# Store queues, residual and x-split schedule, and the ending's TensorE sequence in the fused adapter and stream-mixing kernel

A Trainium2 kernel in raw Bass, reviewed for correctness before it was run.

## The reference

~~~python
import numpy as np
import jax
import jax.numpy as jnp
def _softmax(x, axis=-1):
    return jax.nn.softmax(x, axis=axis)
def _gelu(x):
    return jax.nn.gelu(x, approximate=True)
def _silu(x):
    return jax.nn.silu(x)
def _sigmoid(x):
    return jax.nn.sigmoid(x)
def _layernorm(x, axis=-1, eps=1e-05):
    m = jnp.mean(x, axis=axis, keepdims=True)
    v = jnp.var(x, axis=axis, keepdims=True)
    return (x - m) / jnp.sqrt(v + eps)
def _scatter_add(tgt, idx, src, axis=0):
    return tgt.at[idx].add(src)
def _segment_sum(src, seg, n):
    return jax.ops.segment_sum(src, seg, n)
kernel_name = 'mk_adaln_ffn_d1_seqx_r2_eceb5f'
def setup_inputs(seed: int=0):
    np.random.seed(seed)
    _w = jnp.asarray
    def _rec_inputs():
        import jax
        import jax.numpy as jnp
        _rk = jax.random.key(seed)
        x = -0.000125 + 0.9999 * jax.random.normal(jax.random.fold_in(_rk, 1), (8, 512, 2048), jnp.float32)
        _lenS = 512 - jax.random.randint(jax.random.fold_in(_rk, 7), (8,), 0, max(1, 512 // 4) + 1, jnp.int32)
        _lenS2 = 512 - jax.random.randint(jax.random.fold_in(_rk, 8), (8,), 0, max(1, 512 // 4) + 1, jnp.int32)
        itok_B_3_7 = jax.random.randint(jax.random.fold_in(_rk, 11), (8,), 3, 8, jnp.int32)
        return (x, itok_B_3_7)
    x, itok_B_3_7 = _rec_inputs()
    def _L0_cond_setup():
        import jax, jax.numpy as jnp
        import numpy as np
        MAX_LORAS, OUT, IN = (8, 2048, 2048)
        B, S = (4, 1024)
        key = jax.random.key(seed)
        k1, k2, k3 = jax.random.split(key, 3)
        x = jax.random.normal(k1, (B, S, IN), dtype=jnp.float32)
        weight = jax.random.normal(k2, (MAX_LORAS, OUT, IN), dtype=jnp.float32) * 0.02
        adapter_ids = jax.random.randint(k3, (B,), 0, MAX_LORAS, dtype=jnp.int32)
        return {'x': x, 'weight': weight, 'adapter_ids': adapter_ids}
    _L0_cond_all = _L0_cond_setup()
    _L0_cond_in = {k: v for k, v in _L0_cond_all.items() if k in ('weight',)}
    del _L0_cond_all
    def _L0_ffn_setup():
        import jax, jax.numpy as jnp
        import numpy as np
        N_STREAMS = 4
        DIM = 512
        SINKHORN_ITERS = 50
        SINKHORN_TAU = 0.1
        RMS_EPS = 1.1920929e-07
        def sinkhorn_log(logits, num_iters=SINKHORN_ITERS, tau=SINKHORN_TAU):
            Z = logits / tau
            u0 = jnp.zeros(Z.shape[:-1], Z.dtype)
            v0 = jnp.zeros_like(u0)
            def step(carry, _):
                u, v = carry
                u = -jax.nn.logsumexp(Z + v[..., None, :], axis=-1)
                v = -jax.nn.logsumexp(Z + u[..., :, None], axis=-2)
                return ((u, v), None)
            (u, v), _ = jax.lax.scan(step, (u0, v0), None, length=num_iters)
            return jnp.exp(Z + u[..., :, None] + v[..., None, :])
        key = jax.random.key(seed)
        ks = jax.random.split(key, 6)
        B, T = (4, 1024)
        n, C = (N_STREAMS, DIM)
        wd = n * C
        x = jax.random.normal(ks[0], (B, T, wd), dtype=jnp.float32)
        W_res = 0.01 * jax.random.normal(ks[1], (n * n, wd), dtype=jnp.float32)
        W_pre = 0.01 * jax.random.normal(ks[2], (n, wd), dtype=jnp.float32)
        W_post = 0.01 * jax.random.normal(ks[3], (n, wd), dtype=jnp.float32)
        H_res_base = jnp.full((n, n), -0.5, dtype=jnp.float32)
        H_res_base = H_res_base.at[jnp.arange(n), jnp.arange(n)].set(0.0)
        H_pre_base = jnp.zeros((n,), dtype=jnp.float32).at[0].set(1.0)
        H_post_base = jnp.zeros((n,), dtype=jnp.float32)
        gate = jnp.array([5.0], dtype=jnp.float32)
        W_branch = 1.0 / np.sqrt(C) * jax.random.normal(ks[4], (C, C), dtype=jnp.float32)
        return {'x': x, 'W_res': W_res, 'W_pre': W_pre, 'W_post': W_post, 'H_res_base': H_res_base, 'H_pre_base': H_pre_base, 'H_post_base': H_post_base, 'gate': gate, 'W_branch': W_branch}
    _L0_ffn_all = _L0_ffn_setup()
    _L0_ffn_in = {k: v for k, v in _L0_ffn_all.items() if k in ('W_res', 'W_pre', 'W_post', 'H_res_base', 'H_pre_base', 'H_post_base', 'gate', 'W_branch')}
    del _L0_ffn_all
    return {'x': x, 'itok_B_3_7': itok_B_3_7, 'L0_cond_weight': _L0_cond_in['weight'], 'L0_ffn_W_res': _L0_ffn_in['W_res'], 'L0_ffn_W_pre': _L0_ffn_in['W_pre'], 'L0_ffn_W_post': _L0_ffn_in['W_post'], 'L0_ffn_H_res_base': _L0_ffn_in['H_res_base'], 'L0_ffn_H_pre_base': _L0_ffn_in['H_pre_base'], 'L0_ffn_H_post_base': _L0_ffn_in['H_post_base'], 'L0_ffn_gate': _L0_ffn_in['gate'], 'L0_ffn_W_branch': _L0_ffn_in['W_branch']}
def reference(x, itok_B_3_7, L0_cond_weight, L0_ffn_W_res, L0_ffn_W_pre, L0_ffn_W_post, L0_ffn_H_res_base, L0_ffn_H_pre_base, L0_ffn_H_post_base, L0_ffn_gate, L0_ffn_W_branch):
    import jax
    import jax.numpy as jnp
    def _L0_cond_ref(x, weight, adapter_ids):
        import jax, jax.numpy as jnp
        import numpy as np
        MAX_LORAS, OUT, IN = (8, 2048, 2048)
        B, S = (4, 1024)
        w = weight[adapter_ids]
        return jnp.einsum('bsi,boi->bso', x, w)
    def _L0_ffn_ref(x, W_res, W_pre, W_post, H_res_base, H_pre_base, H_post_base, gate, W_branch):
        import jax, jax.numpy as jnp
        import numpy as np
        N_STREAMS = 4
        DIM = 512
        SINKHORN_ITERS = 50
        SINKHORN_TAU = 0.1
        RMS_EPS = 1.1920929e-07
        def sinkhorn_log(logits, num_iters=SINKHORN_ITERS, tau=SINKHORN_TAU):
            Z = logits / tau
            u0 = jnp.zeros(Z.shape[:-1], Z.dtype)
            v0 = jnp.zeros_like(u0)
            def step(carry, _):
                u, v = carry
                u = -jax.nn.logsumexp(Z + v[..., None, :], axis=-1)
                v = -jax.nn.logsumexp(Z + u[..., :, None], axis=-2)
                return ((u, v), None)
            (u, v), _ = jax.lax.scan(step, (u0, v0), None, length=num_iters)
            return jnp.exp(Z + u[..., :, None] + v[..., None, :])
        B, T, nC = x.shape
        n = N_STREAMS
        C = nC // n
        x_norm = x * jax.lax.rsqrt(jnp.mean(x * x, axis=-1, keepdims=True) + RMS_EPS)
        H_res_logits = (x_norm @ W_res.T).reshape(B, T, n, n) + H_res_base
        H_pre_logits = x_norm @ W_pre.T + H_pre_base
        H_post_logits = x_norm @ W_post.T + H_post_base
        H_res = sinkhorn_log(H_res_logits)
        H_pre = jax.nn.softmax(H_pre_logits, axis=-1)
        H_post = jax.nn.softmax(H_post_logits, axis=-1)
        g = jax.nn.sigmoid(gate)[0]
        I = jnp.eye(n, dtype=H_res.dtype)
        H_res = (1.0 - g) * I + g * H_res
        x_streams = x.reshape(B, T, n, C)
        x_pre = jnp.einsum('btnc,btn->btc', x_streams, H_pre)
        y = x_pre @ W_branch
        x_mixed = jnp.einsum('btij,btjc->btic', H_res, x_streams)
        y_distributed = jnp.einsum('btc,btn->btnc', y, H_post)
        return (x_mixed + y_distributed).reshape(B, T, nC)
    x = x + _L0_ffn_ref(_L0_cond_ref(x, L0_cond_weight, itok_B_3_7), L0_ffn_W_res, L0_ffn_W_pre, L0_ffn_W_post, L0_ffn_H_res_base, L0_ffn_H_pre_base, L0_ffn_H_post_base, L0_ffn_gate, L0_ffn_W_branch)
    return x
_drawn_inputs = setup_inputs
def setup_inputs(seed=0):
    import zlib
    import numpy as np
    out = dict(_drawn_inputs(seed))
    spreads = {'L0_ffn_H_post_base': (0.0, 0.8)}
    factors = {}
    for name, (base, spread) in spreads.items():
        noise = np.random.default_rng([zlib.crc32(name.encode()), seed]).standard_normal(out[name].shape)
        drawn = base * np.exp(spread * noise) if base else spread * noise
        out[name] = jnp.asarray(drawn.astype(out[name].dtype))
    for name, factor in factors.items():
        out[name] = (out[name] * factor).astype(out[name].dtype)
    return out
~~~

## The kernel before

This version passed the check below.

Parts that the change does not touch are left out, as marked.

~~~python
from contextlib import ExitStack
import numpy as np
import concourse.bass as bass
from concourse import mybir
F32 = mybir.dt.float32
F32R = mybir.dt.float32r
I32 = mybir.dt.int32
ACT = mybir.ActivationFunctionType
ALU = mybir.AluOpType
AX = mybir.AxisListType.X
P = 128
BATCHES, TOKENS, DIM = 8, 512, 2048
ADAPTERS = 8
STREAMS = 4
C = DIM // STREAMS
TILES = TOKENS // P
CHUNKS = DIM // P
UNIT_CHUNKS = 2
PASS_UNITS = CHUNKS // UNIT_CHUNKS
UNITS = STREAMS * PASS_UNITS
LO_SLOTS = 4
HI_SLOTS = 4
AHEAD = 2
NRES = STREAMS * STREAMS
NLOGIT = NRES + 2 * STREAMS
GATE = NLOGIT
MIX_PAIRS = TILES * 2
OUT_SLOTS = 4
RMS_EPS = 1.1920929e-07
TAU = 0.1
BLOCKS = 2
FAST = 24
FIRST_X = 3
CONSTANTS_AT = 6
WARM_UP = 40
TURN_AT = {True: (0, 1, 2, 3), False: (1, 5, 8, 11)}
PROJECT_AT = {True: (1, 2, 3, 4), False: (4, 8, 11, 15)}
SPLIT_AT = {True: (0, 0, 1, 1), False: (1, 3, 4, 6)}
GATHER_AT = 5
RMS_AT = 0
STATS_AT = 3
BLOCK_AT = (3, 12)
PAIRS = FAST * 6
PAIRS_AT = {4: 21, 5: 21, 6: 21, 7: 21, 8: 10, 9: 17, 10: 21, 11: 12,
            13: 12, 14: 19, 15: 22, 16: 19, 17: 10, 18: 22, 19: 19, 20: 21}
FINAL_AT = 21
PRE_AT = (8, 13, 17, 21)
PRE_T_AT = (10, 15, 19, 23)
PRE_SPLIT_AT = (11, 16, 20, 24)
Y_AT = (13, 18, 22, 25)
SPREAD_AT = (14, 14, 19, 19, 25, 27, 28, 29)
MIX_TERMS = STREAMS
MIX_AT = {21: 1, 22: 3, 23: 3, 24: 3, 25: 3, 26: 3, 27: 2, 28: 2, 29: 3, 30: 2, 31: 3, 33: 1, 34: 3}
MIX_AT_LAST = {21: 1, 22: 3, 23: 3, 24: 3, 25: 3, 26: 3, 27: 3, 28: 3, 29: 3, 30: 4, 31: 3}
assert sum(PAIRS_AT.values()) == BLOCKS * PAIRS
assert sum(MIX_AT.values()) == sum(MIX_AT_LAST.values()) == MIX_PAIRS * MIX_TERMS
def mix_plan(last):
    terms, plan = 0, {}
    for U, count in (MIX_AT_LAST if last else MIX_AT).items():
        plan[U] = [divmod(k, MIX_TERMS) for k in range(terms, terms + count)]
        terms += count
    return plan
def stores_at(last):
    return {q: U for U, steps in mix_plan(last).items() for q, j in steps if j == MIX_TERMS - 1}
ASKS, DONES = 9, 10
GROUPS, GROUP = 4, P // 4
END_PLANES = TILES * GROUPS
ROWMAX, LOG, SUM, COLMAX, A, B, INV = range(7)
def build(nc, xt, xn, wt, ids, wall, base, wb, out):
    ctx = ExitStack()
    with ctx:
        def sb(name, shape, dt=F32):
            return ctx.enter_context(nc.sbuf_tensor(name, shape, dt))
        def ps(name, shape):
            return ctx.enter_context(nc.psum_tensor(name, shape, F32))
        def sem(name):
            return ctx.enter_context(nc.semaphore(name))
        def raw_and_low(name, shape):
            place = nc.sbuf_base
            raw = sb(name + "_raw", shape)
            assert nc.sbuf_base - place == int(np.prod(shape[1:])) * 4
            return raw, nc.alloc_sbuf_tensor_at(name + "_lo", shape, F32R, offset=place)
        x_hi = sb("x_hi", [P, CHUNKS, TOKENS], F32R)
        grouped = nc.alloc_sbuf_tensor_at("grouped", [P, GROUPS, TILES, C], F32,
                                          offset=nc.sbuf_base - CHUNKS * TOKENS * 4)
        x_raw, x_lo = raw_and_low("x", [P, CHUNKS, TOKENS])
# ... lines 87 to 154 left out
        mix_block_ready, block_mixed = sem("mix_block_ready"), sem("block_mixed")
        out_ready = sem("out_ready")
        step = sem("step")
        mixed = sem("mixed")
        y_spread = sem("y_spread")
        stored_last = sem("stored_last")
        residual_in = [sem(f"residual_in{i}") for i in range(OUT_SLOTS)]
        stored = [sem(f"stored{i}") for i in range(OUT_SLOTS)]
        block = ctx.enter_context(nc.Block())
        def wait_unit(eng, b, unit):
            n, u = divmod(unit, PASS_UNITS)
            if isinstance(b, int) and b * UNITS + unit < 0:
                return
            if u < PASS_UNITS - 1:
                eng.wait_ge(unit_done, (b * STREAMS + n) * (PASS_UNITS - 1) + u + 1)
            else:
                eng.wait_ge(acc_done, (b * STREAMS + n + 1) * TILES)
        def turned_jobs(plan, n, at):
            return [k for k, when in enumerate(plan[n == 0]) if when == at]
        def batches(eng, body, ending):
            for b in range(BATCHES):
                body(b, b % 2, b > 0)
            ending()
        @block.sync
        def _(sp):
            def index(value):
                return value if isinstance(value, int) else sp.snap(value)
            def adapter_of(b):
                return sp.value_load(ids[0:1, bass.ds(b, 1)], min_val=0, max_val=ADAPTERS - 1)
            def load_weights(adapter, b, unit):
                slot = unit % LO_SLOTS
                place = index(adapter * UNITS + unit % UNITS)
                wait_unit(sp, b, unit - LO_SLOTS)
                sp.dma_start(w_raw[:, slot, :, :],
                             wt[bass.ds(place, 1), :, :]
                             .rearrange("a p (k c) -> (a p) k c", k=UNIT_CHUNKS)
                             ).then_inc(w_in[slot], 16)
            def load_x(b, u):
                place = index(b * PASS_UNITS + u)
                wait_unit(sp, b - 1, 3 * PASS_UNITS + u)
                sp.dma_start(x_raw[:, 2 * u:2 * u + 2, :],
                             xt[bass.ds(place, 1), :, :]
                             .rearrange("a p (k s) -> (a p) k s", k=UNIT_CHUNKS)
                             ).then_inc(x_in[u], 16)
            def load_last_residual(q):
                wait_unit(sp, BATCHES - 1, 3 * PASS_UNITS + q)
                (t, h), half = divmod(q, 2), 2 * GROUP
                for i in range(STREAMS):
                    p, s = divmod(i, 2)
                    sp.dma_start(end_out[i * GROUP:(i + 1) * GROUP, 2 * q:2 * q + 2, :],
                                 xn[(BATCHES - 1) * MIX_PAIRS + 2 * t + p,
                                    h * half:(h + 1) * half, s * C:(s + 1) * C]
                                 .rearrange("(e k) c -> k e c", e=2)).then_inc(x_in[q], 16)
            def group_cond(j):
                if j == STREAMS - 1:
                    sp.wait_ge(cond_ready, BATCHES * STREAMS * TILES)
                for g in range(GROUPS):
                    sp.dma_start(grouped[j * GROUP:(j + 1) * GROUP, g, :, :],
                                 cond[g * GROUP:(g + 1) * GROUP, 1, j, :, :]
                                 ).then_inc(cond_grouped, 16)
            def store_planes(t, first, number):
                rows_of = slice(first * GROUP, (first + number) * GROUP)
                planes = slice(t * GROUPS + first, t * GROUPS + first + number)
                sp.wait_ge(out_ready, t * GROUPS + first + number)
                for i in range(STREAMS):
                    p, s = divmod(i, 2)
                    sp.dma_start(out[(BATCHES - 1) * MIX_PAIRS + 2 * t + p, rows_of,
                                     s * C:(s + 1) * C].rearrange("(g k) c -> k g c", g=number),
                                 end_out[i * GROUP:(i + 1) * GROUP, planes, :]
                                 ).then_inc(stored_last, 16)
            def ending():
                store(BATCHES - 2, MIX_PAIRS - 1)
                load_last_residual(MIX_PAIRS - 1)
                sp.wait_ge(acc_done, BATCHES * STREAMS * TILES)
                for j in range(STREAMS):
                    group_cond(j)
                for t in range(TILES - 1):
                    store_planes(t, 0, GROUPS)
                store_planes(TILES - 1, 0, GROUPS // 2)
                store_planes(TILES - 1, GROUPS // 2, GROUPS // 2)
            def rows(t, place):
                return t[bass.ds(place, 1), :, :].rearrange("a p (s c) -> (a p) s c", s=2)
            def store(c, q):
                sp.wait_ge(mixed, 1 + c * MIX_PAIRS + q + 1)
                sp.dma_start(rows(out, c * MIX_PAIRS + q), piece[:, q % OUT_SLOTS, :, :]
                             ).then_inc(stored[q % OUT_SLOTS], 16)
            def body(b, parity, end):
                last = isinstance(b, int) and b == BATCHES - 1
                adapter = adapter_of(b)
                if not end:
                    for u in range(PASS_UNITS):
                        load_x(b, u)
                        if u < AHEAD + 2:
                            load_weights(adapter, b, u)
                        if u == 0:
                            sp.dma_start(base_sb[:], base.to_broadcast([P, NLOGIT + 1])
                                         ).then_inc(base_in, 16)
                    sp.dma_start(wall_raw, wall).then_inc(wall_in, 16)
                    sp.dma_start(wb_raw, wb).then_inc(wb_in, 16)
                else:
                    load_x(b, PASS_UNITS - 1)
                for U in range(UNITS):
                    unit = U + AHEAD + 1
                    if unit < UNITS and (end or U > 0):
                        load_weights(adapter, b, unit)
                    if not last:
                        if unit == UNITS - 1:
                            following = adapter_of(b + 1)
                        if unit >= UNITS:
                            load_weights(following, b, unit)
                    for q in range(MIX_PAIRS):
                        if b > 1 and stores_at(False)[q] + 1 == U + UNITS:
                            store(b - 2, q)
                        if end and stores_at(last)[q] + 1 == U:
                            store(b - 1, q)
                    if not last and U > 3 * PASS_UNITS:
                        load_x(b + 1, U - 3 * PASS_UNITS - 1)
                    if last and U > 3 * PASS_UNITS:
                        load_last_residual(U - 3 * PASS_UNITS - 1)
            batches(sp, body, ending)
            for slot in range(OUT_SLOTS):
                sp.wait_ge(stored[slot], (BATCHES - 1) * 2 * 16)
            sp.wait_ge(stored_last, (TILES + 1) * STREAMS * 16)
        @block.gpsimd
        def _(pool):
            nc.gpsimd.memset(ident[:], 0.0).then_inc(ident_zero, 1)
            pool.wait_ge(ident_zero, 1)
            nc.gpsimd.affine_select(out=ident[:], in_=ident[:], compare_op=ALU.not_equal,
                                    fill=1.0, base=0, pattern=[[-1, P]],
                                    channel_multiplier=1).then_inc(ident_ready, 1)
            def add_residual(c, q):
                place, slot = c * MIX_PAIRS + q, q % OUT_SLOTS
                pool.wait_ge(y_spread, (place + 1) * 2)
                nc.gpsimd.dma_start(piece[:, slot, :, :], xn[bass.ds(place, 1), :, :]
                                    .rearrange("a p (s c) -> (a p) s c", s=2),
                                    accum_op=ALU.add).then_inc(residual_in[slot], 16)
            for c in range(BATCHES - 1):
                for q in range(MIX_PAIRS):
                    add_residual(c, q)
        @block.scalar
        def _(act):
            nc.scalar.preload_act_table_set("natural_log_exp_and_others")
            def w_high(b, unit):
                act.wait_ge(w_in[unit % LO_SLOTS],
                            (b * (UNITS // LO_SLOTS) + unit // LO_SLOTS + 1) * 16)
                wait_unit(act, b, unit - HI_SLOTS)
                nc.scalar.activation(w_hi[:, unit % HI_SLOTS, :, :],
                                     w_raw[:, unit % LO_SLOTS, :, :], ACT.Copy
                                     ).then_inc(w_hi_ready, 1)
            def x_high(b, u):
                act.wait_ge(x_in[u], (b + 1) * 16)
                ks = slice(2 * u, 2 * u + 2)
                nc.scalar.activation(x_hi[:, ks, :], x_raw[:, ks, :], ACT.Copy
                                     ).then_inc(x_hi_ready, 1)
            def evacuate(b, parity, n, t):
                done = (b * STREAMS + n) * TILES + t + 1
                act.wait_ge(acc_done, done)
                if n == 0 and t == 0 and not (isinstance(b, int) and b == 0):
                    act.wait_ge(stats_read, b)
                if n == 0 and not (isinstance(b, int) and b < 2):
                    act.wait_ge(mixed, 1 + (b - 1) * MIX_PAIRS)
                nc.scalar.activation(cond[:, parity, n, t, :], acc[t][:], ACT.Copy
                                     ).then_inc(cond_ready, 1)
# ... lines 318 to 325 left out
            def ending():
# ... lines 327 to 360 left out
                for k in range(C // P):
# ... lines 362 to 366 left out
                    nc.scalar.activation((cond_t, xpre_t)[k % 2][:, 0, :],
                                         (turn_ps, y_ps[0])[k % 2][:], ACT.Copy
                                         ).then_inc(cond_hi_ready, 1)
                    if k == 1:
# ... lines 371 to 377 left out
                answer_log_step(asks, 0)
                act.wait_ge(mixed, 1 + c * MIX_PAIRS)
                weigh_streams(0)
                for t in range(TILES):
                    if t + 1 < TILES:
                        weigh_streams(t + 1)
                    split_pre(t)
                    if t == 0:
                        for slot in range(OUT_SLOTS):
                            act.wait_ge(stored[slot], (BATCHES - 1) * 2 * 16)
                    if t > 0:
                        copy_y(t - 1)
                copy_y(TILES - 1)
                answer_log_step(asks, 1)
                for t in range(TILES):
                    spread_post(t)
                for n in range(END_PLANES):
                    copy_base(n)
            def split_turned(job):
                act.wait_ge(turn_done, job + 1)
                if not (isinstance(job, int) and job == 0):
                    act.wait_ge(project_done, job)
                nc.scalar.activation(cond_t[:, 0, :], turn_ps[:], ACT.Copy
                                     ).then_inc(cond_hi_ready, 1)
            def answer(asked, o, i, func, scale=1.0):
                act.wait_ge(act_ask, asked)
                nc.scalar.activation(o, i, func, scale=scale).then_inc(act_done, 1)
            def copy_logits(b):
                act.wait_ge(project_done, b * STREAMS * TILES)
                nc.scalar.activation(xpre[0:2 * NLOGIT, :], logit_ps[0:2 * NLOGIT, :],
                                     ACT.Copy).then_inc(logit_copied, 1)
# ... lines 409 to 416 left out
            def answer_log_step(asks, k):
                ask = asks + (3 if k == 0 else 6)
                if k > 0:
                    answer(ask, vec[:, LOG, :], vec[:, SUM, :], ACT.Ln)
# ... lines 421 to 424 left out
            def spread_y(c, q):
                slot, (t, p) = q % OUT_SLOTS, divmod(q, 2)
                act.wait_ge(y_ready, c * TILES + t + 1)
                act.wait_ge(stored[slot], (c * MIX_PAIRS + q) // OUT_SLOTS * 16)
                for s in range(2):
                    nc.scalar.activation(piece[:, slot, s, :], y_ps[t % 2][:], ACT.Copy,
                                         scale=logit[:, t, NRES + STREAMS + 2 * p + s:][:, 0:1]
                                         ).then_inc(y_spread, 1)
            def body(b, parity, end):
                last = isinstance(b, int) and b == BATCHES - 1
                if not end:
                    for u in range(FIRST_X):
                        x_high(b, u)
                        if u < AHEAD:
                            w_high(b, u)
                asks, dones = (b - 1) * ASKS, (b - 1) * DONES
                for U in range(UNITS):
                    n, u = divmod(U, PASS_UNITS)
                    if u == 0 and (n > 0 or end):
                        tile_of_previous_pass(b, parity, n, TILES - 1)
                    if U + AHEAD < UNITS:
                        w_high(b, U + AHEAD)
                    elif not last:
                        w_high(b + 1, U + AHEAD - UNITS)
                    for k in turned_jobs(SPLIT_AT, n, u):
                        if n > 0 or end:
                            split_turned((b * STREAMS + n - 1) * TILES + k)
                    if end and U == RMS_AT:
                        answer_rms(asks, dones)
                    if end and U == STATS_AT - 1:
                        copy_logits(b)
                    if end and U < 2:
                        x_high(b, PASS_UNITS - 2 + U)
                    if not last and U >= 3 * PASS_UNITS + 2:
                        x_high(b + 1, U - 3 * PASS_UNITS - 2)
                    if not end and U + AHEAD in range(FIRST_X, PASS_UNITS):
                        x_high(b, U + AHEAD)
                    if not end and U == CONSTANTS_AT:
                        act.wait_ge(wall_in, 16)
                        nc.scalar.activation(wall_sb[:, :, 0:NLOGIT], wall_raw, ACT.Copy
                                             ).then_inc(const_hi, 1)
                        act.wait_ge(wb_in, 16)
                        nc.scalar.activation(wb_sb[:, 0, :, :], wb_raw, ACT.Copy
                                             ).then_inc(const_hi, 1)
                        act.wait_ge(ident_ready, 1)
                        nc.scalar.activation(minus_ident[:], ident[:], ACT.Copy, scale=-1.0
                                             ).then_inc(minus_ready, 1)
                        act.wait_ge(base_in, 16)
                        nc.scalar.activation(gate[:, 0:1], base_sb[:, GATE:GATE + 1], ACT.Exp,
                                             scale=-1.0).then_inc(gate_exp, 1)
                    if end and U == STATS_AT:
                        answer_softmaxes(asks)
                    if end and U in BLOCK_AT:
                        answer_log_step(asks, BLOCK_AT.index(U))
                    for t in range(TILES):
                        if end and U == PRE_SPLIT_AT[t]:
                            act.wait_ge(pre_turned, (b - 1) * TILES + t + 1)
                            if t > 0:
                                act.wait_ge(y_ready, (b - 1) * TILES + t)
                            nc.scalar.activation(xpre_t[:, 0, :], y_ps[t % 2][:], ACT.Copy
                                                 ).then_inc(pre_hi_ready, 1)
                    for q in range(MIX_PAIRS):
                        if end and U == SPREAD_AT[q]:
                            spread_y(b - 1, q)
                    if u == PASS_UNITS - 1:
# ... lines 490 to 493 left out
        def _(dve):
            term_written, count = [0, 0], [0]
            def w_low(b, unit):
                dve.wait_ge(w_hi_ready, b * UNITS + unit + 1)
                lo, hi = unit % LO_SLOTS, unit % HI_SLOTS
                nc.vector.tensor_tensor(w_lo[:, lo, :, :], w_raw[:, lo, :, :],
                                        w_hi[:, hi, :, :].bitcast(F32), ALU.subtract
                                        ).then_inc(w_lo_ready, 1)
            def x_low(b, u):
                dve.wait_ge(x_hi_ready, b * PASS_UNITS + u + 1)
                ks = slice(2 * u, 2 * u + 2)
# ... lines 505 to 507 left out
            def constants():
# ... lines 509 to 524 left out
                nc.vector.tensor_copy(select[:], by_stream.unsqueeze(2).to_broadcast(
                    [P, GROUPS, STREAMS, GROUP])).then_inc(masks_ready, 1)
                dve.wait_ge(gate_exp, 1)
                nc.vector.tensor_scalar(gate[:, 1:2], gate[:, 0:1], 1.0, None, ALU.add
# ... lines 529 to 532 left out
                nc.vector.tensor_scalar(gate[:, 2:3], gate[:, 1:2], -1.0, 1.0, ALU.mult,
                                        ALU.add).then_inc(mixed, 1)
                dve.wait_ge(mixed, 1)
            def turned_low(job):
                dve.wait_ge(cond_hi_ready, job + 1)
# ... lines 538 to 540 left out
            def body(b, parity, end, alone=False):
# ... lines 542 to 544 left out
                def mark(ins):
                    ins.then_inc(step, 1)
                    count[0] += 1
                    return count[0]
                def after(number):
                    dve.wait_ge(step, number)
                def link(ins):
                    after(mark(ins))
# ... lines 553 to 630 left out
                chain, pairs = [0, 0], [0]
                def scale_pairs(number):
                    for _ in range(number):
                        if pairs[0] % PAIRS == 0:
# ... lines 635 to 684 left out
                def mix_term(c, side, q, j):
                    (t, p), slot = divmod(q, 2), q % OUT_SLOTS
                    if j == 0:
                        dve.wait_ge(residual_in[slot], (c * 2 + q // OUT_SLOTS + 1) * 16)
                    for s in range(2):
                        i = 2 * p + s
# ... lines 691 to 697 left out
                        if j == STREAMS - 1 and s == 1:
                            ins.then_inc(mixed, 1)
                        else:
                            term_written[s] = mark(ins)
                def share_ending():
# ... lines 703 to 730 left out
                    def add_base(n):
                        dve.wait_ge(base_ready, n + 1)
                        dve.wait_ge(block_mixed, n + 1)
                        tt(end_out[:, n, :], end_bank[n % len(end_bank)][:], end_out[:, n, :],
                           ALU.add).then_inc(out_ready, 1)
                    block_of(0)
                    for t in range(TILES):
                        if t + 1 < TILES:
                            block_of(t + 1)
                        for g in range(GROUPS):
                            add_base(t * GROUPS + g)
                if alone:
                    share_ending()
                    return
                if first:
                    for u in range(FIRST_X):
                        x_low(b, u)
                        if u < AHEAD:
                            w_low(b, u)
                for U in range(UNITS):
                    n, u = divmod(U, PASS_UNITS)
                    if U + AHEAD < UNITS:
                        w_low(b, U + AHEAD)
                    if not last and U + AHEAD >= UNITS:
                        w_low(b + 1, U + AHEAD - UNITS)
                    if first and U + AHEAD in range(FIRST_X, PASS_UNITS):
                        x_low(b, U + AHEAD)
                    if first and U == CONSTANTS_AT:
                        constants()
                    for k in turned_jobs(SPLIT_AT, n, u):
                        if n > 0 or end:
                            turned_low((b * STREAMS + n - 1) * TILES + k)
                    if not last and U >= 3 * PASS_UNITS + 2:
                        x_low(b + 1, U - 3 * PASS_UNITS - 2)
                    if not end:
                        continue
                    if U == RMS_AT:
                        mean_square()
                    if U < 2:
                        x_low(b, PASS_UNITS - 2 + U)
                    if U == STATS_AT:
                        statistics()
                    for t in range(TILES):
                        if U == PRE_SPLIT_AT[t]:
                            pre_low(t)
                    if U in BLOCK_AT:
                        log_step(BLOCK_AT.index(U))
                    if U in PRE_AT and U < FINAL_AT:
                        for j in range(STREAMS):
                            scale_pairs(1)
                            pre_term(PRE_AT.index(U), j)
                        scale_pairs(PAIRS_AT[U] - STREAMS)
                    else:
                        scale_pairs(PAIRS_AT.get(U, 0))
                    if U == FINAL_AT:
                        final_matrix()
                    steps = mix_plan(last).get(U, ())
                    for place, (q, j) in enumerate(steps):
                        if U in PRE_AT and place < STREAMS:
                            pre_term(PRE_AT.index(U), place)
                        mix_term(c, 1 - parity, q, j)
                    if U in PRE_AT and U >= FINAL_AT:
                        for j in range(len(steps), STREAMS):
                            pre_term(PRE_AT.index(U), j)
                    if b > 1:
                        for q, j in mix_plan(False).get(U + UNITS, ()):
                            mix_term(c - 1, parity, q, j)
            batches(dve, body, lambda: body(BATCHES, 0, True, alone=True))
        @block.tensor
        def _(pe):
            def half_unit(b, U, half):
                n, u = divmod(U, PASS_UNITS)
                if not half:
                    pe.wait_ge(w_lo_ready, b * UNITS + U + 1)
                if n == 0 and not half:
                    pe.wait_ge(x_lo_ready, b * PASS_UNITS + u + 1)
# ... lines 807 to 841 left out
            def gather(b):
                pe.wait_ge(logit_copied, b)
                for t in range(TILES):
                    mm = nc.tensor.matmul(turn_ps[:, t * NLOGIT:(t + 1) * NLOGIT],
                                          xpre[0:2 * NLOGIT, t * P:(t + 1) * P], pair_sum[:],
                                          start=True, stop=True)
                mm.then_inc(logit_gathered, 1)
            def turn_pre(c, t):
                tile = c * TILES + t
                pe.wait_ge(pre_ready, tile + 1)
                pe.wait_ge(y_spread, (c * TILES + max(0, t - 1)) * STREAMS)
                for k in range(C // P):
                    cols = slice(k * P, (k + 1) * P)
                    mm = nc.tensor.transpose(y_ps[t % 2][:, cols], xpre[:, cols], ident[:])
                mm.then_inc(pre_turned, 1)
            def branch(c, t, bank):
                pe.wait_ge(pre_lo_ready, c * TILES + t + 1)
                for k in range(C // P):
                    cols = slice(k * P, (k + 1) * P)
                    high, low = xpre_t[:, 0, cols], xpre_t[:, 1, cols]
                    for m, (stationary, half) in enumerate(((high, 0), (high, 1), (low, 0))):
                        mm = nc.tensor.matmul(bank[:], stationary, wb_sb[:, half, k, :],
                                              start=(k == 0 and m == 0),
                                              stop=(k == C // P - 1 and m == 2))
                mm.then_inc(y_ready, 1)
            def ending():
                first_tile, job = (BATCHES - 1) * TILES, (BATCHES * STREAMS - 1) * TILES
                def turn_last(k):
                    if k == 0:
                        pe.wait_ge(cond_ready, job + TILES - 1)
                    if k == 1:
                        pe.wait_ge(mixed, 1 + (BATCHES - 1) * MIX_PAIRS)
                    else:
                        pe.wait_ge(cond_lo_ready, job + max(0, k - 1))
                    for t in range(TILES):
                        if k == 0 and t == TILES - 1:
                            pe.wait_ge(cond_ready, job + TILES)
                        mm = nc.tensor.transpose((turn_ps, y_ps[0])[k % 2][:, t * P:(t + 1) * P],
                                                 end_c[:, STREAMS - 1, t, k * P:(k + 1) * P],
                                                 ident[:])
                    mm.then_inc(turn_done, 1)
                def turn_terms(t):
                    pe.wait_ge(pre_weighed, (t + 1) * STREAMS)
                    if t > 1:
                        pe.wait_ge(pre_lo_ready, first_tile + t - 1)
                    for k in range(C // P):
                        cols = slice(k * P, (k + 1) * P)
                        for j in range(STREAMS):
                            mm = nc.tensor.matmul(y_ps[t % 2][:, cols], end_term[:, j, t, cols],
                                                  ident[:], start=(k == 0 and j == 0),
                                                  stop=(k == C // P - 1 and j == STREAMS - 1),
                                                  skip_group_check=True)
                    mm.then_inc(pre_turned, 1)
                def take_pre(t):
                    pe.wait_ge(minus_ready, 1)
                    pe.wait_ge(pre_hi_ready, first_tile + t + 1)
                    nc.tensor.matmul(y_ps[t % 2][:], minus_ident[:], xpre_t[:, 0, :],
                                     start=False, stop=True, skip_group_check=True
                                     ).then_inc(pre_taken, 1)
                def sum_base(n):
                    t, bank = n // GROUPS, n % len(end_bank)
                    pe.wait_ge(x_in[n // 2], (BATCHES + STREAMS) * 16)
                    pe.wait_ge(y_block_ready, (t + 1) * STREAMS)
# ... lines 905 to 911 left out
                def spread_matrix():
                    pe.wait_ge(matrix_ready, 1)
                    width = TILES * NRES
                    for g in range(GROUPS):
                        mm = nc.tensor.matmul(logit_ps[:, g * width:(g + 1) * width],
                                              select[:, g, :, :].rearrange("p j k -> p (j k)"),
                                              kern[:], start=True, stop=True)
                    mm.then_inc(kern_spread, 1)
                def mix_group(n):
                    t, bank = n // GROUPS, n % len(end_bank)
                    pe.wait_ge(mix_block_ready, t + 1)
                    if n >= len(end_bank):
                        pe.wait_ge(out_ready, n - len(end_bank) + 1)
                    nc.tensor.matmul(end_bank[bank][:], mix_block[:, t, n % GROUPS, :],
                                     grouped[:, n % GROUPS, t, :], start=True, stop=True
                                     ).then_inc(block_mixed, 1)
                turn_last(0)
# ... lines 929 to 932 left out
                gather(BATCHES)
                pe.wait_ge(acc_free, BATCHES * STREAMS * TILES)
                turn_terms(0)
                for t in range(TILES):
                    if t + 1 < TILES:
                        turn_terms(t + 1)
                    take_pre(t)
                    branch(BATCHES - 1, t, acc[t])
                pe.wait_ge(masks_ready, 3)
                pe.wait_ge(y_copied, TILES)
                for n in range(END_PLANES):
                    sum_base(n)
                spread_matrix()
                pe.wait_ge(base_ready, END_PLANES)
                pe.wait_ge(cond_grouped, GROUPS * STREAMS * 16)
                for n in range(END_PLANES):
                    mix_group(n)
            def body(b, parity, end):
                for H in range(2 * UNITS):
                    U, half = divmod(H, 2)
                    n = U // PASS_UNITS
                    half_unit(b, U, half)
                    if n > 0 or end:
                        job = (b * STREAMS + n - 1) * TILES
                        plane, side = (n - 1, parity) if n > 0 else (STREAMS - 1, 1 - parity)
                        at = H % (2 * PASS_UNITS)
                        for k in turned_jobs(PROJECT_AT, n, at):
                            project(plane, k, job + k)
                        for k in turned_jobs(TURN_AT, n, at):
                            if n == 1 and k == 0 and not end:
                                pe.wait_ge(const_ready, 3)
                            if n == 1 and k == 0 and end:
                                pe.wait_ge(stats_read, b)
                            turn(cond[:, side, plane, :, :], job, k)
                    if end and H == GATHER_AT:
                        gather(b)
                    for t in range(TILES):
                        if end and half and U == PRE_T_AT[t]:
                            turn_pre(b - 1, t)
                        if end and half and U == Y_AT[t]:
                            branch(b - 1, t, y_ps[t % 2])
            pe.wait_ge(ident_ready, 1)
# ... lines 975 to 977 left out
def kernel(x, itok_B_3_7, L0_cond_weight, L0_ffn_W_res, L0_ffn_W_pre, L0_ffn_W_post,
# ... lines 979 to 1002 left out
    args = [nc.dram_tensor(name, a.shape, mybir.dt.from_np(a.dtype), kind="ExternalInput").ap()
            for name, a in arrays.items()]
    out = nc.dram_tensor("out", (BATCHES * MIX_PAIRS, P, 2 * C), F32, kind="ExternalOutput").ap()
# ... lines 1006 to 1010 left out
~~~

## The change

The change takes the output stores of batches 0 to 6 off the sync queue and puts them on the gpsimd queue, interleaved with the accumulating residual loads. It shares the last batch's plane stores between the sync and scalar queues. It retimes the x high/low splits through one table, `X_AT`, moves one y spread and several mix terms earlier, and lets the last batch's second transpose start once y has been spread. It also adds nine throwaway matmuls before `spread_matrix`, so that TensorE stays busy and its clock stays up for the final mix.

~~~diff
--- before.py
+++ after.py
@@ -32,12 +32,14 @@
 FAST = 24
 FIRST_X = 3
 CONSTANTS_AT = 6
 WARM_UP = 40
+WARM_END = 9
 TURN_AT = {True: (0, 1, 2, 3), False: (1, 5, 8, 11)}
 PROJECT_AT = {True: (1, 2, 3, 4), False: (4, 8, 11, 15)}
 SPLIT_AT = {True: (0, 0, 1, 1), False: (1, 3, 4, 6)}
 GATHER_AT = 5
+X_AT = {28: (0,), 29: (1,), 30: (2,), 31: (3,), 32: (4,), 33: (5,), 34: (6, 7)}
 RMS_AT = 0
 STATS_AT = 3
 BLOCK_AT = (3, 12)
 PAIRS = FAST * 6
@@ -47,12 +49,12 @@
 PRE_AT = (8, 13, 17, 21)
 PRE_T_AT = (10, 15, 19, 23)
 PRE_SPLIT_AT = (11, 16, 20, 24)
 Y_AT = (13, 18, 22, 25)
-SPREAD_AT = (14, 14, 19, 19, 25, 27, 28, 29)
+SPREAD_AT = (14, 14, 19, 19, 25, 26, 28, 29)
 MIX_TERMS = STREAMS
-MIX_AT = {21: 1, 22: 3, 23: 3, 24: 3, 25: 3, 26: 3, 27: 2, 28: 2, 29: 3, 30: 2, 31: 3, 33: 1, 34: 3}
-MIX_AT_LAST = {21: 1, 22: 3, 23: 3, 24: 3, 25: 3, 26: 3, 27: 3, 28: 3, 29: 3, 30: 4, 31: 3}
+MIX_AT = {21: 1, 22: 3, 23: 3, 24: 3, 25: 3, 26: 4, 27: 3, 28: 2, 29: 3, 30: 2, 31: 3, 33: 1, 34: 1}
+MIX_AT_LAST = {21: 1, 22: 3, 23: 3, 24: 3, 25: 3, 26: 4, 27: 3, 28: 3, 29: 4, 30: 4, 31: 1}
 assert sum(PAIRS_AT.values()) == BLOCKS * PAIRS
 assert sum(MIX_AT.values()) == sum(MIX_AT_LAST.values()) == MIX_PAIRS * MIX_TERMS
 def mix_plan(last):
     terms, plan = 0, {}
@@ -170,8 +172,26 @@
             else:
                 eng.wait_ge(acc_done, (b * STREAMS + n + 1) * TILES)
         def turned_jobs(plan, n, at):
             return [k for k, when in enumerate(plan[n == 0]) if when == at]
+        def x_units(b, U, end):
+            units = [(b, u) for u in X_AT.get(U + UNITS, ())] if end else []
+            return units + [(b + 1, u) for u in X_AT.get(U, ()) if b < BATCHES - 1]
+        def store_ending(eng, streams):
+            def store_planes(t, first, number):
+                rows_of = slice(first * GROUP, (first + number) * GROUP)
+                planes = slice(t * GROUPS + first, t * GROUPS + first + number)
+                eng.wait_ge(out_ready, t * GROUPS + first + number)
+                for i in streams:
+                    p, s = divmod(i, 2)
+                    eng.dma_start(out[(BATCHES - 1) * MIX_PAIRS + 2 * t + p, rows_of,
+                                      s * C:(s + 1) * C].rearrange("(g k) c -> k g c", g=number),
+                                  end_out[i * GROUP:(i + 1) * GROUP, planes, :]
+                                  ).then_inc(stored_last, 16)
+            for t in range(TILES - 1):
+                store_planes(t, 0, GROUPS)
+            store_planes(TILES - 1, 0, GROUPS // 2)
+            store_planes(TILES - 1, GROUPS // 2, GROUPS // 2)
         def batches(eng, body, ending):
             for b in range(BATCHES):
                 body(b, b % 2, b > 0)
             ending()
@@ -211,34 +231,16 @@
                 for g in range(GROUPS):
                     sp.dma_start(grouped[j * GROUP:(j + 1) * GROUP, g, :, :],
                                  cond[g * GROUP:(g + 1) * GROUP, 1, j, :, :]
                                  ).then_inc(cond_grouped, 16)
-            def store_planes(t, first, number):
-                rows_of = slice(first * GROUP, (first + number) * GROUP)
-                planes = slice(t * GROUPS + first, t * GROUPS + first + number)
-                sp.wait_ge(out_ready, t * GROUPS + first + number)
-                for i in range(STREAMS):
-                    p, s = divmod(i, 2)
-                    sp.dma_start(out[(BATCHES - 1) * MIX_PAIRS + 2 * t + p, rows_of,
-                                     s * C:(s + 1) * C].rearrange("(g k) c -> k g c", g=number),
-                                 end_out[i * GROUP:(i + 1) * GROUP, planes, :]
-                                 ).then_inc(stored_last, 16)
             def ending():
-                store(BATCHES - 2, MIX_PAIRS - 1)
                 load_last_residual(MIX_PAIRS - 1)
                 sp.wait_ge(acc_done, BATCHES * STREAMS * TILES)
                 for j in range(STREAMS):
                     group_cond(j)
-                for t in range(TILES - 1):
-                    store_planes(t, 0, GROUPS)
-                store_planes(TILES - 1, 0, GROUPS // 2)
-                store_planes(TILES - 1, GROUPS // 2, GROUPS // 2)
+                store_ending(sp, (0, 1))
             def rows(t, place):
                 return t[bass.ds(place, 1), :, :].rearrange("a p (s c) -> (a p) s c", s=2)
-            def store(c, q):
-                sp.wait_ge(mixed, 1 + c * MIX_PAIRS + q + 1)
-                sp.dma_start(rows(out, c * MIX_PAIRS + q), piece[:, q % OUT_SLOTS, :, :]
-                             ).then_inc(stored[q % OUT_SLOTS], 16)
             def body(b, parity, end):
                 last = isinstance(b, int) and b == BATCHES - 1
                 adapter = adapter_of(b)
                 if not end:
@@ -261,13 +263,8 @@
                         if unit == UNITS - 1:
                             following = adapter_of(b + 1)
                         if unit >= UNITS:
                             load_weights(following, b, unit)
-                    for q in range(MIX_PAIRS):
-                        if b > 1 and stores_at(False)[q] + 1 == U + UNITS:
-                            store(b - 2, q)
-                        if end and stores_at(last)[q] + 1 == U:
-                            store(b - 1, q)
                     if not last and U > 3 * PASS_UNITS:
                         load_x(b + 1, U - 3 * PASS_UNITS - 1)
                     if last and U > 3 * PASS_UNITS:
                         load_last_residual(U - 3 * PASS_UNITS - 1)
@@ -287,11 +284,25 @@
                 pool.wait_ge(y_spread, (place + 1) * 2)
                 nc.gpsimd.dma_start(piece[:, slot, :, :], xn[bass.ds(place, 1), :, :]
                                     .rearrange("a p (s c) -> (a p) s c", s=2),
                                     accum_op=ALU.add).then_inc(residual_in[slot], 16)
-            for c in range(BATCHES - 1):
-                for q in range(MIX_PAIRS):
-                    add_residual(c, q)
+            def store(c, q):
+                pool.wait_ge(mixed, 1 + c * MIX_PAIRS + q + 1)
+                nc.gpsimd.dma_start(out[bass.ds(c * MIX_PAIRS + q, 1), :, :]
+                                    .rearrange("a p (s c) -> (a p) s c", s=2),
+                                    piece[:, q % OUT_SLOTS, :, :]
+                                    ).then_inc(stored[q % OUT_SLOTS], 16)
+            for b in range(1, BATCHES):
+                last = b == BATCHES - 1
+                for U in range(UNITS):
+                    for q in range(MIX_PAIRS):
+                        if b > 1 and stores_at(False)[q] + 1 == U + UNITS:
+                            store(b - 2, q)
+                        if stores_at(last)[q] + 1 == U:
+                            store(b - 1, q)
+                        if U == SPREAD_AT[q]:
+                            add_residual(b - 1, q)
+            store(BATCHES - 2, MIX_PAIRS - 1)
         @block.scalar
         def _(act):
             nc.scalar.preload_act_table_set("natural_log_exp_and_others")
             def w_high(b, unit):
@@ -392,8 +403,9 @@
                 for t in range(TILES):
                     spread_post(t)
                 for n in range(END_PLANES):
                     copy_base(n)
+                store_ending(act, (2, 3))
             def split_turned(job):
                 act.wait_ge(turn_done, job + 1)
                 if not (isinstance(job, int) and job == 0):
                     act.wait_ge(project_done, job)
@@ -452,12 +464,10 @@
                     if end and U == RMS_AT:
                         answer_rms(asks, dones)
                     if end and U == STATS_AT - 1:
                         copy_logits(b)
-                    if end and U < 2:
-                        x_high(b, PASS_UNITS - 2 + U)
-                    if not last and U >= 3 * PASS_UNITS + 2:
-                        x_high(b + 1, U - 3 * PASS_UNITS - 2)
+                    for place in x_units(b, U, end):
+                        x_high(*place)
                     if not end and U + AHEAD in range(FIRST_X, PASS_UNITS):
                         x_high(b, U + AHEAD)
                     if not end and U == CONSTANTS_AT:
                         act.wait_ge(wall_in, 16)
@@ -759,16 +769,16 @@
                         constants()
                     for k in turned_jobs(SPLIT_AT, n, u):
                         if n > 0 or end:
                             turned_low((b * STREAMS + n - 1) * TILES + k)
-                    if not last and U >= 3 * PASS_UNITS + 2:
-                        x_low(b + 1, U - 3 * PASS_UNITS - 2)
                     if not end:
+                        for place in x_units(b, U, end):
+                            x_low(*place)
                         continue
                     if U == RMS_AT:
                         mean_square()
-                    if U < 2:
-                        x_low(b, PASS_UNITS - 2 + U)
+                    for place in x_units(b, U, end):
+                        x_low(*place)
                     if U == STATS_AT:
                         statistics()
                     for t in range(TILES):
                         if U == PRE_SPLIT_AT[t]:
@@ -869,9 +879,9 @@
                 def turn_last(k):
                     if k == 0:
                         pe.wait_ge(cond_ready, job + TILES - 1)
                     if k == 1:
-                        pe.wait_ge(mixed, 1 + (BATCHES - 1) * MIX_PAIRS)
+                        pe.wait_ge(y_spread, (BATCHES - 1) * TILES * STREAMS)
                     else:
                         pe.wait_ge(cond_lo_ready, job + max(0, k - 1))
                     for t in range(TILES):
                         if k == 0 and t == TILES - 1:
@@ -941,8 +951,11 @@
                 pe.wait_ge(masks_ready, 3)
                 pe.wait_ge(y_copied, TILES)
                 for n in range(END_PLANES):
                     sum_base(n)
+                for _ in range(WARM_END):
+                    nc.tensor.matmul(turn_ps[:], ident[:], end_out[:, END_PLANES - 1, :],
+                                     start=True, stop=True)
                 spread_matrix()
                 pe.wait_ge(base_ready, END_PLANES)
                 pe.wait_ge(cond_grouped, GROUPS * STREAMS * 16)
                 for n in range(END_PLANES):
~~~

## The check

The check is the build for the chip, then a run in the instruction-level simulator with its race detector on. The run must end, and the outputs must be finite and agree with the reference within bounds. The ways it can end:

A. it passes
B. a data race: two accesses to the same memory (SBUF, PSUM or DRAM) that nothing orders, a PSUM bank conflict among them
C. a semaphore race: a wait that different increments can meet, or an increment or clear that is not ordered with a wait and can change what the wait sees
D. deadlock or hang: instructions wait on each other for ever, whether the build finds the cycle, the simulator stops, or the run times out
E. NaN or inf turns up in an output or on the way
F. wrong values: finite, but they differ from the reference by more than the check allows
G. a read of memory that was never written or still holds another tile's data, or an access out of bounds
H. the build refuses the kernel: no space, an operand or instruction that the hardware rules do not allow, or a check of the builder such as low-precision accumulation
I. the chip stops the program with an error

## The review, before the run

**Pool queue order.** The new mix plan completes q0 to q7 at U = 22, 24, 25, 26, 27, 29, 31, 34, and the last plan at 22, 24, 25, 26, 27, 29, 30, 31. Pool therefore runs add 0–3, store 0, store 1, add 4, store 2, add 5, store 3, store 4, add 6, add 7, store 5.
- Each store sits ahead of adds that DVE needs only later. Add 4 follows store 1 (mixed at U=24), and DVE first needs add 4 at term 16 (U=26). Add 6 follows store 4 (U=27) and is needed at U=29.
- ACT's `spread_y` for q4 to q7 needs stores 0 to 3, all issued earlier.
- The leftovers q6 and q7 are stored at U=0 and U=3 of the next body. The final `store(BATCHES - 2, MIX_PAIRS - 1)` closes batch 6. There is no cycle.

**Counts.**
- Both mix plans sum to 32.
- `stored[slot]` still gets 14 stores of 16.
- `stored_last` gets 5 calls × 2 streams × 2 queues × 16 = 320, which equals `(TILES + 1) * STREAMS * 16`.
- `y_spread` reaches 7 × 16 = 112, which equals `(BATCHES - 1) * TILES * STREAMS`.

**x splits.** `X_AT` gives units 0–3 at U=28–31 and units 4, 5, (6, 7) at U=0, 1, 2 of the next body, in the same order on ACT and DVE. TensorE needs unit 4 at U=4 and unit 6 at U=6. ACT answers the RMS request and copies the logits before the x splits of those trips. This is safe.

**`turn_last(1)`.** It overwrites `y_ps[0]`, whose last outside readers are the spreads, so waiting on `y_spread` suffices. ACT still waits on `mixed` before `weigh_streams(0)`.

**Scalar-queue stores.** They come after all of `copy_base`, and each waits on `out_ready`. ACT has no later request to answer. This is safe.

**Warm-up matmuls: the least trusted place.** The shapes fit: fp32 `ident`, 512 columns, one bank. The earlier logit reads of `turn_ps` appear ordered before this point through `pre_weighed`. The moving operand `end_out[:, END_PLANES - 1, :]` is the problem.

Plane 15 has three writers in the ending:
- Sync loads the residual into it, and `sum_base(15)` waits for that through `x_in[7]`.
- ACT's `copy_base(15)` must put the summed base back into it. That body is not shown. However, DVE's `add_base` waits on `base_ready` and then reads `end_out[:, n, :]` as the base, so the base has to be there.
- DVE then adds the mix result to it after `block_mixed`.

The DVE write is ordered, because `mix_group(15)` completes after the warm-up matmuls on the same in-order engine.

The ACT write is not ordered. `copy_base(15)` most likely waits only for `sum_base(15)`, and the nine matmuls are issued directly behind that without incrementing any semaphore. So nothing makes ACT wait for their reads.

In the other direction, `pe.wait_ge(base_ready, END_PLANES)` stands only after the warm-up and after `spread_matrix`. A bank-reuse wait inside `sum_base` could cover earlier planes only, since plane 15 cannot be copied before it is summed.

TensorE therefore reads plane 15 nine times in the same interval in which ACT overwrites it. The product in `turn_ps` is discarded, so the values would not suffer. The race detector judges accesses rather than use, and this is a read and a write of the same SBUF bytes that nothing orders. Waiting for `base_ready` before the warm-up, or reading a tensor nobody writes then, would close it.

**Numerics.** No value that reaches the output is computed differently.

Chances: A 10%, B 82%, C 2%, D 2%, E 0.5%, F 1%, G 1%, H 1%, I 0.5%.

Forecast: B.

## The result

The version failed with a data race.

~~~text
RaceCondition: Single-core race (core 0)
WRITE(x_raw) without proper synchronization with prior op READ(x_raw) which is PE instruction #7589, but this WRITE is only synchronized with PE instructions through #7580.
Prior Instruction I-25645 :  PE Matmult out=[dt.float32@turn_ps_set:[[512, 128], [1, 512]]] in=[dt.float32@x_raw_set+7680:[[8192, 128], [1, 512]], dt.float32@ident_set:[[128, 128], [1, 128]]] start_tensor_calc=True stop_tensor_calc=True tile_size=(128, 128) tile_position=(0, 0) 
Current Instruction I-5139 : ACT Activation wait:S[base_summed]>=16 out=[dt.float32@x_raw_set+7680:[[8192, 128], [1, 512]]] in=[dt.float32@acc3_set:[[512, 128], [1, 512]], 0, 1, 0] func=ActivationFunctionType.Copy  update:S[base_ready]++1
~~~

## The repair

A later version passed the same check. Against the failing version:

~~~diff
--- before.py
+++ after.py
@@ -947,19 +947,19 @@
                     if t + 1 < TILES:
                         turn_terms(t + 1)
                     take_pre(t)
                     branch(BATCHES - 1, t, acc[t])
                 pe.wait_ge(masks_ready, 3)
                 pe.wait_ge(y_copied, TILES)
                 for n in range(END_PLANES):
                     sum_base(n)
                 for _ in range(WARM_END):
-                    nc.tensor.matmul(turn_ps[:], ident[:], end_out[:, END_PLANES - 1, :],
+                    nc.tensor.matmul(turn_ps[:], ident[:], y_sb[:, TILES - 1, :],
                                      start=True, stop=True)
                 spread_matrix()
                 pe.wait_ge(base_ready, END_PLANES)
                 pe.wait_ge(cond_grouped, GROUPS * STREAMS * 16)
                 for n in range(END_PLANES):
                     mix_group(n)
             def body(b, parity, end):
                 for H in range(2 * UNITS):
                     U, half = divmod(H, 2)
~~~

## Why

**The fault.** Three things meet at plane 15 of `end_out`:

- The change adds `for _ in range(WARM_END):` with `nc.tensor.matmul(turn_ps[:], ident[:], end_out[:, END_PLANES - 1, :],`. That is nine TensorE reads of the plane.
- Directly before them TensorE runs `for n in range(END_PLANES): sum_base(n)`, whose last trip is plane 15.
- On ScalarE, `for n in range(END_PLANES): copy_base(n)` writes the summed base. The tool shows one such ACT instruction writing these same bytes.

**The arithmetic.** `END_PLANES = TILES * GROUPS` is 16, and a plane holds `C` = 512 elements, so plane 15 starts at 15 × 512 = 7680. The message gives that offset on both sides. The matmul reads `x_raw_set+7680:[[8192, 128], [1, 512]]` and writes `turn_ps_set`. The activation writes the same pattern, reads `acc3_set` and increments `base_ready`. The message reports `end_out` under `x_raw`, so the two share bytes; the allocation line is left out.

**The order of events.**
1. TensorE finishes `sum_base(15)`. The ACT instruction's only printed wait is `S[base_summed]>=16`, which the sixteenth sum meets.
2. That wait covers TensorE through #7580. The read in conflict is #7589, nine instructions later, which equals `WARM_END = 9`. If each call is one instruction, #7581 to #7589 are the warm-up matmuls and the tool names the last.
3. These matmuls carry no `then_inc`, and the ACT instruction waits on nothing that TensorE signals after them. It may overwrite the plane while TensorE still reads it.

The later line `pe.wait_ge(base_ready, END_PLANES)` holds back only what TensorE issues after it. It stands behind the warm-up loop and `spread_matrix()`, so it does not order the earlier reads against the ACT write.

DVE also writes plane 15, in `add_base`. That write waits for `block_mixed`, which `mix_group` increments later on TensorE, so it follows the warm-up.

**The repair.** It changes one operand: `end_out[:, END_PLANES - 1, :]` becomes `y_sb[:, TILES - 1, :]`. The warm-up then no longer touches the bytes ScalarE is about to write, and the reported pair of accesses is gone. This is a cure of the conflict, not a way of hiding it. The line `pe.wait_ge(y_copied, TILES)` already stands before `sum_base`, and by its name it orders the reads after the copies into `y_sb`. The writers of `y_sb` are left out, but the repaired version passed the same check.

No other line differs. The pool-queue stores, the store split over two queues, `X_AT`, the mix plans and the new `y_spread` wait in `turn_last` all remain in the passing version, so none of them caused the failure.

**An alternative, not run.** Moving `pe.wait_ge(base_ready, END_PLANES)` in front of the warm-up would order the reads after ScalarE's writes. TensorE would then wait before the warm-up instead of after it.

**Not settled.** The message names one matmul. Whether the other eight would have been reported too is not shown.

## On a chip

Probably only the checker objects: the code discards the warm-up product, no printed line names `turn_ps` afterwards, and a TensorE read does not alter what ScalarE writes. The Trainium skill's page "SBUF — State Buffer" gives TensorE and ScalarE their own ports and says neither waits on anyone, so no stall over SBUF ports is expected either; no chip run was shown.

## The review in hindsight

The review named the cause and chose the right letter. The deciding step was to list the writes to plane 15 in the ending and then ask which wait orders each against the warm-up reads: "the nine matmuls are issued directly behind that without incrementing any semaphore." It inferred the hidden ACT write from `add_base`, which waits on `base_ready` and then reads `end_out[:, n, :]`; the tool's message confirms both the write and its wait on the sixteenth sum.

It also noticed that `pe.wait_ge(base_ready, END_PLANES)` stands too late to help. It did not let the discarded product count as an excuse.

Of its two suggested cures, "reading a tensor nobody writes then" is what the repair does. The other, waiting for `base_ready` first, was not run.

## What to carry to other kernels

A dummy instruction added only to keep an engine busy still makes real accesses, and its operands need ordering like any others, even when its result is thrown away. When an instruction is inserted after one whose semaphore releases another engine, check what the released engine reads and writes against the newcomer's operands, because that semaphore does not cover the newcomer. Feed such filler from a tensor whose writes the issuing engine has already waited for and that nobody writes during the interval, and check who else uses the bank it fills in the same way.
